# A change to a kernel

A Trainium2 kernel in raw Bass. Each change is traced through the code before it is run; then its result is given, and at the end why.

## The inputs

The reference program's inputs, by name, type and shape:

~~~text
x: float32 [8, 256, 512]
ctx_2048: float32 [8, 256, 512]
mask_BxS2_bk0: bool [8, 256]
g_xattn: float32 [2]
g_ffn: float32 [2]
L0_xattn_QW: float32 [256, 256]
L0_xattn_Qb: float32 [256]
L0_xattn_KW: float32 [256, 256]
L0_xattn_Kb: float32 [256]
L0_xattn_VW: float32 [256, 256]
L0_xattn_Vb: float32 [256]
L0_ffn_gate_weight: float32 [32, 512]
L0_ffn_gate_up_proj: float32 [32, 384, 512]
L0_ffn_down_proj: float32 [32, 512, 192]
L0_ffn_similarity: float32 [32, 32]
L1_ffn_gate_w: float32 [512, 8]
L1_ffn_w1: float32 [8, 512, 256]
L1_ffn_b1: float32 [8, 256]
L1_ffn_w2: float32 [8, 256, 512]
L1_ffn_b2: float32 [8, 512]
L1_ffn_shared_w1: float32 [512, 512]
L1_ffn_shared_b1: float32 [512]
L1_ffn_shared_w2: float32 [512, 512]
L1_ffn_shared_b2: float32 [512]
~~~

## The kernel

This version passes the check below. Parts that the changes do not touch are left out, as marked.

~~~python
import concourse.bass as bass
from concourse import mybir
from concourse.alu_op_type import AluOpType as ALU
from contextlib import ExitStack
F32 = mybir.dt.float32
F16 = mybir.dt.float16
BF16 = mybir.dt.bfloat16
I32 = mybir.dt.int32
U32 = mybir.dt.uint32
U8 = mybir.dt.uint8
ACT = mybir.ActivationFunctionType
AX = mybir.AxisListType
P = 128
NB, S, L = 8, 256, 512
T = NB * S // P
TB = S // P
KC = L // P
EPS = 1e-5
QT = L // P
E0, TOPK, PRIM, F0 = 32, 8, 4, 192
FH = F0 // 2
THRESHOLD = 0.5
ROW = L + E0
# ... lines 24 to 27 left out
NONE = 4096
def at(i, per, k):
    return i * per + k
def flamingo_kernel(nc, x, ctx, ctx_t, mask, gains, w_qkv, b_qkv, gate0, sim, w_up, w_down,
                    gate1, w1, b1, w2, b2, sw1, sb1, sw2, sb2, out):
    es = ExitStack()
    with es:
        def sb(name, shape, dt=F32):
            return es.enter_context(nc.sbuf_tensor(name, shape, dt))
        def sem(name):
            return es.enter_context(nc.semaphore(name))
        x_v = x.rearrange("n (j p) l -> p (n j) l", p=P)
        out_v = out.rearrange("n (j p) l -> p (n j) l", p=P)
        def dram(name, shape):
            return nc.dram_tensor(name, shape, F32, kind="Internal").ap()
# ... lines 43 to 49 left out
        bank = [es.enter_context(nc.psum_tensor(f"bank{i}", [P, 512], F32)) for i in range(8)]
        X = sb("X", [P, T, L])
        XL = sb("XL", [P, T, L])
        xl_flat = XL[:].rearrange("p t l -> p (t l)")
        big = sb("big", [P, 2 * QT * L])
        ident = sb("ident", [P, P])
        eps_t = sb("eps_t", [P, 1])
        gain_in = sb("gain_in", [P, 4])
# ... lines 58 to 61 left out
        W = sb("W", [P, 3, TB, S])
        WB = sb("WB", [P, 3, TB])
        vbg = sb("vbg", [P, TB])
        qkv = sb("qkv", [P, 4 * TB * L])
        qT, kT, C = (qkv[:, k * TB * L:(k + 1) * TB * L].rearrange("p (j l) -> p j l", j=TB) for k in (0, 1, 3))
        v = qkv[:, 2 * TB * L:3 * TB * L].rearrange("p (j e) -> p j e", j=QT)
        attn = big[:, 0:QT * L].rearrange("p (j l) -> p j l", j=QT)
        attnT = big[:, QT * L:].rearrange("p (j l) -> p j l", j=QT)
        negmax = sb("negmax", [P, QT])
        sumexp = sb("sumexp", [P, QT])
        rsum = sb("rsum", [P, QT])
        XN = [sb(f"XN{b}", [P, L]) for b in range(2)]
        XT = [sb(f"XT{b}", [P, KC, P]) for b in range(2)]
        gate0_sb = sb("gate0_sb", [P, KC, E0])
        gate1_sb = sb("gate1_sb", [P, KC, E1])
        simd = sb("simd", [P, P])
        below = sb("below", [P, P], BF16)
        ones_b = sb("ones_b", [P, P], BF16)
        iota_e = sb("iota_e", [P, E0])
        iota_p = sb("iota_p", [P, P, TOPK], F16)
        iota_g = sb("iota_g", [P, G0 + 2, TOPK], F16)
        ones_e = sb("ones_e", [P, E0])
        token1 = sb("token1", [P, T])
        lg = sb("lg", [P, T, E0])
        e32 = sb("e32", [P, T, E0])
        v8 = sb("v8", [P, T, TOPK])
# ... lines 88 to 116 left out
        ended = sb("ended", [E0, G0 + 2], BF16)
# ... lines 118 to 121 left out
        tab = [sb(f"tab{k}", [1, G0 + 2], I32) for k in range(2)]
# ... lines 123 to 125 left out
        XG = [sb(f"XG{b}", [P, ROW]) for b in range(2)]
        gi = [sb(f"gi{b}", [P, 1], I32) for b in range(2)]
        si = [sb(f"si{b}", [P, 1], I32) for b in range(2)]
        XE = sb("XE", [P, KC, P])
# ... lines 130 to 139 left out
        hm = sb("hm", [P, 512])
        hT = sb("hT", [P, KC, P])
        Y = [sb(f"Y{b}", [P, L]) for b in range(2)]
        cw = [sb(f"cw{b}", [P, 1]) for b in range(2)]
        cbuf = sb("cbuf", [P, 2 * TB * L + 2 * KC * S])
        C4 = cbuf[:, 0:2 * TB * L].rearrange("p (b j l) -> p b j l", b=2, j=TB)
        CT = cbuf[:, 2 * TB * L:].rearrange("p (b c m) -> p b c m", b=2, c=KC)
        w1_sb = cbuf[:, 0:2 * KC * F1].rearrange("p (b c f) -> p b c f", b=2, c=KC)
        w2_sb = cbuf[:, 2 * KC * F1:].rearrange("p (b k l) -> p b k l", b=2, k=2)
        mask_u = sb("mask_u", [P, NB, S], U8)
        mmul = qkv[:, 0:NB * S].rearrange("p (n m) -> p n m", n=NB)
        madd = qkv[:, NB * S:].rearrange("p (n m) -> p n m", n=NB)
        vgain = sb("vgain", [P, NB])
        XT4 = big[:, 0:KC * S].rearrange("p (c s) -> p c s", c=KC)
        sc4, attn4, attnT4 = (big[:, KC * S + k * TB * S:KC * S + (k + 1) * TB * S].rearrange("p (j m) -> p j m", j=TB)
                              for k in range(3))
        negmax4 = sb("negmax4", [P, TB])
        sumexp4 = sb("sumexp4", [P, TB])
        rsum4 = sb("rsum4", [P, TB])
        class Log:
            def __init__(self, eng, name):
                self.eng, self.sem, self.n = eng, sem(name), 0
            def __call__(self, ins):
                ins.then_inc(self.sem, 1)
                self.n += 1
            def wait(self):
                self.eng.wait_ge(self.sem, self.n)
# ... lines 167 to 176 left out
        vb_added = sem("vb_added")
        qk_mm, v_mm, s_mm, t_mm, a_mm = (sem(f"{k}_mm") for k in "qk v s t a".split())
        act1 = sem("act1")
        max_ready = sem("max_ready")
        rsum_ok = sem("rsum_ok")
        attn_ready = sem("attn_ready")
        dve1 = sem("dve1")
        st_ok = [sem(f"st_ok{k}") for k in range(4)]
        mv_ok = [sem(f"mv_ok{k}") for k in range(4)]
        x_st = sem("x_st")
        xn2, tr2, xt2, lg2 = sem("xn2"), sem("tr2"), sem("xt2"), sem("lg2")
        row0_st = sem("row0_st")
        exp_in, exp_ok = sem("exp_in"), sem("exp_ok")
        hot_ok, hotT, hotT_ok, simr = sem("hot_ok"), sem("hotT"), sem("hotT_ok"), sem("simr")
        comb_ok = sem("comb_ok")
        comb_st = sem("comb_st")
        chosen_ok, pos_mm = sem("chosen_ok"), sem("pos_mm")
        simr_ok = sem("simr_ok")
        hots_ok = [sem(f"hots_ok{m}") for m in range(2)]
        hots_scaled = [sem(f"hots_scaled{m}") for m in range(2)]
        hots_mm = [sem(f"hots_mm{m}") for m in range(2)]
        ended_ok, tab_mm = sem("ended_ok"), sem("tab_mm")
        lg_ok = sem("lg_ok")
        tab_ok = [sem(f"tab_ok{m}") for m in range(2)]
        lst_ok = sem("lst_ok")
        gathers_begun, adds_begun, pool_done, all_stored = (
            sem(k) for k in "gathers_begun adds_begun pool_done all_stored".split())
        mask_ok, vgain_ok = sem("mask_ok"), sem("vgain_ok")
        c4_in = [sem(f"c4_in{b}") for b in range(2)]
        x3_in = [sem(f"x3_in{q}") for q in range(4)]
        (xn4, x4_mm, xt4, s4_mm, sc_ok, max4, exp4, t4_mm, at4, rs4_ok, r4_mm, dve4) = (
            sem(k) for k in "xn4 x4_mm xt4 s4_mm sc_ok max4 exp4 t4_mm at4 rs4_ok r4_mm dve4".split())
        s_in, b_in, xn5, sb2_ok, sb2_added, yb_ok = (sem(k) for k in "s_in b_in xn5 sb2_ok sb2_added yb_ok".split())
        row1_st = [sem(f"row1_st{b}") for b in range(2)]
        out_st = [sem(f"out_st{b}") for b in range(2)]
        def expert_sems(m, names):
            return {n: sem(f"{n}{m}") for n in names.split()}
        per_tile = "tr_mm xe_ready up_mm hm_ready ht_mm ht_ready down_mm y_ready "
        sparse = per_tile + "wload_a wload_b weights_ready gath_a gath_b gi_ok si_ok cw_ok scattered "
        M0 = expert_sems("0", sparse + "act_ready")
        M1 = expert_sems("1", sparse + "pre_ok")
        MS = expert_sems("_shared", per_tile + "pre_ok")
# ... lines 219 to 224 left out
        def pairs_of(eng, m, gmax):
            return eng.value_load(pairs_i[m][0:1, 0:1], min_val=0, max_val=gmax // 2 - 3) + 3
        @block.sync
        def _(sp):
            def context(n):
                return ctx[bass.ds(n, 1), :, :].rearrange("a (j p) l -> p (a j) l", p=P)
            for q in range(4):
                sp.dma_start(X[:, 4 * q:4 * q + 4, :], x_v[:, 4 * q:4 * q + 4, :]).then_inc(x_in[q], 16)
                if q == 0:
# ... lines 234 to 236 left out
                    sp.dma_start(C, context(0)).then_inc(ctx_in, 16)
            sp.dma_start(gate0_sb[:], gate0).then_inc(r_in, 16)
            sp.dma_start(gate1_sb[:], gate1).then_inc(r_in, 16)
            sp.wait_ge(const_ok, 4)
# ... lines 241 to 250 left out
            for q in range(4):
                sp.wait_ge(xn2, 4 * q + 4)
                sp.dma_start(rows0_v[:, 4 * q:4 * q + 4, 0:L], XL[:, 4 * q:4 * q + 4, :]).then_inc(row0_st, 16)
            sp.wait_ge(comb_ok, 1)
            sp.dma_start(rows0_v[:, :, L:ROW], comb[:]).then_inc(comb_st, 16)
            def load_weights(M, m, n_experts, load):
                def one(e, b, wait):
                    if wait is not None:
                        sp.wait_ge(M["down_mm"], wait)
                    load(e, b, (M["wload_a"], M["wload_b"])[b])
# ... lines 261 to 272 left out
            def load0(e, b, s):
                sp.dma_start(wup[:, b:b + 1, :, :], w_up[bass.ds(e, 1), :, :, :].rearrange("e p c f -> p e c f")).then_inc(s, 16)
                sp.dma_start(wdn[0:FH, b:b + 1, :, :], w_down[bass.ds(e, 1), :, :, :].rearrange("e p k l -> p e k l")).then_inc(s, 16)
            sp.wait_ge(tab_ok[0], 1)
            load_weights(M0, 0, E0, load0)
            def load_ctx4(n, b):
                sp.dma_start(C4[:, b, :, :], context(n)).then_inc(c4_in[b], 16)
                sp.dma_start(CT[:, b:b + 1, :, :], ctx_t[bass.ds(n, 1), :, :, :].rearrange("a p c m -> p a c m")).then_inc(c4_in[b], 16)
# ... lines 281 to 296 left out
            def store_row1(t, b, n):
                sp.wait_ge(xn5, n)
                sp.dma_start(rows1_v[:, bass.ds(t, 1), 0:L],
                             XN[b][:].rearrange("p (a l) -> p a l", a=1)).then_inc(row1_st[b], 16)
            def store_out(t, b, n):
                sp.wait_ge(MS["y_ready"], n)
                sp.dma_start(out_v[:, bass.ds(t, 1), :],
                             Y[b][:].rearrange("p (a l) -> p a l", a=1)).then_inc(out_st[b], 16)
# ... lines 305 to 314 left out
            def load1(e, b, s):
                sp.dma_start(w1_sb[:, b:b + 1, :, :], w1[bass.ds(e, 1), :, :, :].rearrange("e p c f -> p e c f")).then_inc(s, 16)
                sp.dma_start(w2_sb[:, b:b + 1, :, :], w2[bass.ds(e, 1), :, :, :].rearrange("e p k l -> p e k l")).then_inc(s, 16)
# ... lines 318 to 328 left out
        def _(pool):
            pool.memset(ident[:], 0.0).then_inc(const_ok, 1)
            pool.memset(eps_t[:], EPS).then_inc(const_ok, 1)
            pool.memset(ones_b[:], 1.0).then_inc(const_ok, 1)
            pool.memset(simd[:], 0.0).then_inc(const_ok, 1)
            pool.memset(below[:], 1.0).then_inc(const_ok, 1)
# ... lines 335 to 362 left out
            pool.wait_ge(vgain_ok, 1)
            pool.tensor_scalar(mmul, mmul, float(L) ** -0.5, None, ALU.mult).then_inc(mask_ok, 1)
            def experts(M, m, width, rows, dest, gmax):
                pool.wait_ge(lst_ok, m + 1)
                gath = (M["gath_a"], M["gath_b"])
                def gather(g, b, count):
                    pool.tensor_copy(gi[b][:], lst_i[m][:, bass.ds(g, 1)]).then_inc(M["gi_ok"], 1)
                    pool.wait_ge(M["gi_ok"], count)
                    pool.sem_inc(gathers_begun, 1)
                    pool.indirect_dma_start(out=XG[b][:, 0:width], out_offset=None, in_=rows,
                                            in_offset=bass.IndirectOffsetOnAxis(ap=gi[b][:, 0:1], axis=0),
                                            bounds_check=NB * S - 1, oob_is_err=False).then_inc(gath[b], 16)
# ... lines 375 to 377 left out
                def take(g, b, n):
                    pool.wait_ge(M["tr_mm"], n)
                    pool.wait_ge(M["cw_ok"], n)
                    gather(g + 2, b, n + 2)
                def add(g, b, n, added):
                    if added is not None:
                        pool.wait_ge(M["scattered"], added)
                    pool.tensor_copy(si[b][:], lst_i[m][:, bass.ds(g, 1)]).then_inc(M["si_ok"], 1)
                    pool.wait_ge(M["si_ok"], n)
                    pool.wait_ge(M["y_ready"], n + 2)
                    pool.sem_inc(adds_begun, 1)
                    pool.indirect_dma_start(out=dest, out_offset=bass.IndirectOffsetOnAxis(ap=si[b][:, 0:1], axis=0),
                                            in_=Y[b][:], in_offset=None, bounds_check=NB * S - 1,
                                            oob_is_err=False, compute_op=ALU.add).then_inc(M["scattered"], 16)
# ... lines 392 to 403 left out
                for b in range(2):
                    pool.wait_ge(gath[b], at(pairs, 16, 16))
                pool.sem_inc(pool_done, 1)
            pool.wait_ge(row0_st, 16 * 4)
            pool.wait_ge(comb_st, 16)
            pool.wait_ge(x_st, 16 * NB)
            experts(M0, 0, ROW, rows0_d, x2_d, G0)
            pool.wait_ge(sb2_ok, 1)
            with pool.Fori(0, T) as t:
                pool.wait_ge(xn5, at(t, 1, 1))
                pool.tensor_tensor(X[:, bass.ds(t, 1), :], X[:, bass.ds(t, 1), :],
# ... lines 415 to 421 left out
        def _(act):
            act.wait_ge(w_in, 48)
            act.activation(gain[:], gain_in[:], ACT.Tanh).then_inc(gain_ok, 1)
            act.wait_ge(gain_ok, 1)
            act.activation(vbg[:], WB[:, 2, :], ACT.Copy, scale=gain[:, 0:1]).then_inc(vbg_ok, 1)
            act.wait_ge(const_ok, 2)
            def roots(k, lo, hi, count):
                act.wait_ge(mv_ok[k], count)
                act.activation(rstd[k][:, lo:hi, :], mv[k][:, lo:hi, 1:2], ACT.Sqrt,
                               bias=eps_t[:, 0:1]).then_inc(std_ok[k], 1)
            for q in range(4):
                roots(0, 4 * q, 4 * q + 4, 4 * q + 4)
            def project(n):
                for j in range(4):
                    act.wait_ge(qk_mm, at(n, 4, j + 1))
                    dst, b = (qT, 0) if j < 2 else (kT, 1)
                    act.activation(dst[:, j % 2, :], bank[j][:], ACT.Identity,
                                   bias=WB[:, b, j % 2:j % 2 + 1]).then_inc(act1, 1)
            def values(n):
                for j in range(2):
                    act.wait_ge(v_mm, at(n, 2, j + 1))
                    act.activation(v[:, 2 * j:2 * j + 2, :], bank[2 + j][:].rearrange("p (a e) -> p a e", a=2),
                                   ACT.Copy).then_inc(act1, 1)
            def exps(n):
                for j in range(QT):
                    act.wait_ge(max_ready, at(n, QT, j + 1))
                    act.activation(attn[:, j, :], bank[4 + j][:], ACT.Exp, bias=negmax[:, j:j + 1],
                                   accum_out=sumexp[:, j:j + 1]).then_inc(act1, 1)
            project(0)
            values(0)
            exps(0)
            with act.Fori(0, NB - 1) as i:
                project(i + 1)
                values(i + 1)
                exps(i + 1)
            roots(1, 0, T, T)
            def evac2(b, n):
                act.wait_ge(tr2, n)
                act.activation(XT[b][:], bank[b][:].rearrange("p (c q) -> p c q", c=KC), ACT.Copy).then_inc(xt2, 1)
            def evac_logits2(t, b, n):
                act.wait_ge(lg2, n)
                act.activation(lg[:, bass.ds(t, 1), :], bank[4 + b][:, 0:E0].rearrange("p (a e) -> p a e", a=1),
                               ACT.Copy).then_inc(lg_ok, 1)
            act.sem_inc(lg_ok, 2)
            evac2(0, 1)
            with act.Fori(0, T // 2 - 1) as i:
                evac2(1, at(i, 2, 2))
                evac_logits2(i * 2, 0, at(i, 2, 1))
                evac2(0, at(i, 2, 3))
                evac_logits2(i * 2 + 1, 1, at(i, 2, 2))
            evac2(1, T)
            evac_logits2(T - 2, 0, T - 1)
            evac_logits2(T - 1, 1, T)
            act.wait_ge(row0_st, 16 * 4)
            act.wait_ge(exp_in, 2)
            act.activation(e32[:], e32[:], ACT.Exp).then_inc(exp_ok, 1)
            act.activation(e8[:], e8[:], ACT.Exp).then_inc(exp_ok, 1)
            for q in range(4):
                act.wait_ge(hotT, q + 1)
                act.activation(hotT_sb[:, 4 * q:4 * q + 4, :], bank[q][:].rearrange("p (t q) -> p t q", t=4),
                               ACT.Copy).then_inc(hotT_ok, 1)
            for q in range(4):
                act.wait_ge(simr, q + 1)
                act.activation(simr_sb[:, 4 * q:4 * q + 4, :, :],
                               bank[4 + q][:].rearrange("p (t j e) -> p t j e", t=4, j=4),
                               ACT.Copy).then_inc(simr_ok, 1)
            def scale_places(m, K):
                with act.Fori(0, T // 2) as i:
                    for b in range(2):
                        act.wait_ge(hots_ok[m], at(i, 4, 2 * b + 1))
                        act.activation(hot_p[b][:, :, 0:K], hot_p[b][:, :, 0:K], ACT.Copy,
                                       scale=token1[:, bass.ds(i * 2 + b, 1)]).then_inc(hots_scaled[m], 1)
            scale_places(0, TOPK)
            def take_rows(M, n):
                act.wait_ge(M["tr_mm"], n)
                act.activation(XE[:], bank[0][:].rearrange("p (c q) -> p c q", c=KC), ACT.Copy).then_inc(M["xe_ready"], 1)
            def silu(g1):
                act.wait_ge(M0["up_mm"], g1)
                act.activation(sg[:, 0:F0], bank[1][:, 0:F0], ACT.Silu).then_inc(M0["act_ready"], 1)
# ... lines 501 to 511 left out
            def evac4(n):
                for j in range(TB):
                    act.wait_ge(x4_mm, at(n, 2, j + 1))
                    act.activation(XT4[:, :, j * P:(j + 1) * P], bank[j][:].rearrange("p (c q) -> p c q", c=KC),
                                   ACT.Copy).then_inc(xt4, 1)
            def evac_attn4(n):
                act.wait_ge(t4_mm, at(n, 1, 1))
                act.activation(attnT4, bank[2][:].rearrange("p (m s) -> p m s", m=2), ACT.Copy).then_inc(at4, 1)
            def exps4(n):
                for j in range(TB):
                    act.wait_ge(max4, at(n, 2, j + 1))
                    act.activation(attn4[:, j, :], sc4[:, j, :], ACT.Exp, bias=negmax4[:, j:j + 1],
                                   accum_out=sumexp4[:, j:j + 1]).then_inc(exp4, 1)
# ... lines 525 to 533 left out
            def gelu(M, g1, width):
                act.wait_ge(M["pre_ok"], g1)
                act.activation(hm[:, 0:width], sg[:, 0:width], ACT.Gelu).then_inc(M["hm_ready"], 1)
# ... lines 537 to 558 left out
        def _(pe):
            def project(n):
                pe.wait_ge(ctx_in, at(n, 16, 16))
                pe.wait_ge(xl_ready, at(n, 2, 2))
                for j in range(4):
                    w, e = j // 2, j % 2
                    for d in range(TB):
                        rhs = XL[:, bass.ds(n * TB + d, 1), :] if w == 0 else C[:, d, :]
                        mm = pe.matmul(bank[j][:], W[:, w, d, e * P:(e + 1) * P], rhs,
                                       start=(d == 0), stop=(d == TB - 1))
                    mm.then_inc(qk_mm, 1)
            def values(n):
                pe.wait_ge(act1, at(n, 10, 4))
                for lt in range(QT):
                    for d in range(TB):
                        mm = pe.matmul(bank[2 + lt // 2][:, (lt % 2) * S:(lt % 2 + 1) * S],
                                       C[:, d, lt * P:(lt + 1) * P], W[:, 2, d, :],
                                       start=(d == 0), stop=(d == TB - 1))
                    if lt % 2:
                        mm.then_inc(v_mm, 1)
            def scores(n, first):
                for j in range(QT):
                    if not first:
                        pe.wait_ge(dve1, at(n - 1, 6, 6 + j + 1))
                    for e in range(TB):
                        mm = pe.matmul(bank[4 + j][:], qT[:, e, j * P:(j + 1) * P], kT[:, e, :],
                                       start=(e == 0), stop=(e == TB - 1))
                    mm.then_inc(s_mm, 1)
            def transposes(n):
                for j in range(QT):
                    pe.wait_ge(attn_ready, at(n, QT, j + 1))
                    for k in range(QT):
                        mm = pe.transpose(bank[4 + j][:, k * P:(k + 1) * P], attn[:, j, k * P:(k + 1) * P],
                                          ident[:])
                    mm.then_inc(t_mm, 1)
            def apply(n):
                pe.wait_ge(dve1, at(n, 6, 6 + 4))
                for d in range(TB):
                    for k in range(QT):
                        mm = pe.matmul(bank[d][:], v[:, k, d * P:(d + 1) * P], attnT[:, k, :],
                                       start=(k == 0), stop=(k == QT - 1))
                    mm.then_inc(a_mm, 1)
# ... lines 601 to 603 left out
            values(0)
            scores(0, True)
            with pe.Fori(0, NB - 1) as i:
                pe.wait_ge(dve1, at(i, 6, 6))
                pe.wait_ge(act1, at(i, 10, 6))
# ... lines 609 to 613 left out
                scores(i + 1, False)
            transposes(NB - 1)
            pe.wait_ge(dve1, 6 * NB)
            pe.wait_ge(act1, 10 * NB)
            apply(NB - 1)
            def transpose_tile(dst, src, done):
                for c in range(KC):
                    mm = pe.transpose(dst[:, c * P:(c + 1) * P], src[:, c * P:(c + 1) * P], ident[:])
                mm.then_inc(done, 1)
            def tr(t, b, n):
                pe.wait_ge(xn2, n)
                for c in range(KC):
                    mm = pe.transpose(bank[b][:, c * P:(c + 1) * P], XL[:, t, c * P:(c + 1) * P], ident[:])
                mm.then_inc(tr2, 1)
            def logits(b, n):
                pe.wait_ge(xt2, n)
                pe.wait_ge(lg_ok, n)
                for c in range(KC):
                    mm = pe.matmul(bank[4 + b][:, 0:E0], XT[b][:, c, :], gate0_sb[:, c, :],
                                   start=(c == 0), stop=(c == KC - 1))
                mm.then_inc(lg2, 1)
            pe.wait_ge(r_in, 32)
            pe.wait_ge(dve1, 6 * NB + 6)
            tr(0, 0, 1)
            for t in range(T):
                if t + 1 < T:
                    tr(t + 1, (t + 1) % 2, t + 2)
                logits(t % 2, t + 1)
            for t in range(T):
                if t % 4 == 0:
                    pe.wait_ge(hot_ok, t // 4 + 1)
                mm = pe.transpose(bank[t // 4][:, (t % 4) * P:(t % 4 + 1) * P],
                                  hot[:, t, PRIM:TOPK, :].rearrange("p k e -> p (k e)"), ident[:])
                if t % 4 == 3:
                    mm.then_inc(hotT, 1)
            pe.wait_ge(const_ok, 16)
            for t in range(T):
                if t % 4 == 0:
                    pe.wait_ge(hotT_ok, t // 4 + 1)
                mm = pe.matmul(bank[4 + t // 4][:, (t % 4) * P:(t % 4 + 1) * P], hotT_sb[:, t, :], simd[:],
                               start=True, stop=True)
                if t % 4 == 3:
                    mm.then_inc(simr, 1)
            def positions(m, E):
                pe.wait_ge(chosen_ok, m + 1)
                ch = chosen[:, :, 0:E]
                out_pos = bank[0][:, 0:T * E].rearrange("p (t e) -> p t e", t=T)
                pe.matmul(out_pos, below[:], ch, start=True, stop=False)
                for t in range(T - 1):
                    later = T - 1 - t
                    pe.matmul(out_pos[:, t + 1:T, :], ones_b[:],
                              ch[:, t:t + 1, :].to_broadcast([P, later, E]), start=False, stop=False)
                pe.matmul(out_pos, zero_g[:, 0:P], ch, start=False, stop=True)
                for t in range(T):
                    mm = pe.matmul(bank[1][:, 0:E], ones_b[:], ch[:, t, :], start=(t == 0), stop=(t == T - 1))
                mm.then_inc(pos_mm, 1)
            def lists(m, E, K, G):
                pe.wait_ge(ended_ok, m + 1)
                pe.matmul(bank[3][0:1, 0:G + 2], ones_b[0:E, 0:1], ended[0:E, 0:G + 2], start=True,
                          stop=True).then_inc(tab_mm, 1)
                dst = bank[2][:, 0:G + 2]
                pe.sem_inc(hots_mm[m], 2)
                pe.matmul(dst, iota_p[:, :, 0], zero_g[:, 0:G + 2], start=True, stop=False)
                with pe.Fori(0, T // 2) as i:
                    for b in range(2):
                        pe.wait_ge(hots_ok[m], at(i, 4, 2 * b + 2))
                        pe.wait_ge(hots_scaled[m], at(i, 2, b + 1))
                        for k in range(K):
                            mm = pe.matmul(dst, hot_p[b][:, :, k], hot_g[b][:, 0:G + 2, k], start=False, stop=False)
                        mm.then_inc(hots_mm[m], 1)
                pe.matmul(dst, iota_p[:, :, 0], zero_g[:, 0:G + 2], start=False, stop=True).then_inc(hots_mm[m], 1)
            positions(0, E0)
            lists(0, E0, TOPK, G0)
            def down(M, b, ready, free, chunks, size, wd, last_wait):
                pe.wait_ge(M["ht_ready"], ready)
                pe.wait_ge(M["y_ready"], free)
                for k in range(chunks):
                    mm = pe.matmul(bank[3 + b][:], hT[0:size, k, :], wd(k), start=(k == 0), stop=(k == chunks - 1))
                mm.then_inc(M["down_mm"], 1)
            def hidden_transposes(M, n, chunks, size):
                pe.wait_ge(M["hm_ready"], n)
                for k in range(chunks):
                    mm = pe.transpose(bank[2][0:size, k * P:(k + 1) * P], hm[:, k * size:(k + 1) * size], ident[:])
                mm.then_inc(M["ht_mm"], 1)
            def experts(M, m, wu, wd, width, size, gmax):
# ... lines 699 to 702 left out
                def expert_of(g):
                    return pe.value_load(tab[m][0:1, bass.ds(g, 1)], min_val=0, max_val=31)
                def tr(b, n):
                    pe.wait_ge(gath[b], n)
                    transpose_tile(bank[0], XG[b], M["tr_mm"])
                def place(w, e, k):
                    p = bass.ds((e % 2), 1)
                    return w[0:size if w is wd else P, p, k, :]
                def tile(g, b, gcount, i, first, last):
                    e = expert_of(g)
                    pe.wait_ge(M["weights_ready"], e + 1)
                    pe.wait_ge(M["xe_ready"], g + 1)
                    for c in range(KC):
                        mm = pe.matmul(bank[1][:, 0:width], XE[:, c, :], place(wu, e, c), start=(c == 0), stop=(c == KC - 1))
                    mm.then_inc(M["up_mm"], 1)
                    if not last:
                        tr(1 - b, gcount)
                    if not first:
                        ed = expert_of(g - 1)
                        down(M, 1 - b, g, g, 2, size, lambda k: place(wd, ed, k), None)
                    hidden_transposes(M, g + 1, 2, size)
# ... lines 724 to 735 left out
            def tr4(n):
                pe.wait_ge(xn4, at(n, 2, 2))
                for j in range(TB):
                    transpose_tile(bank[j], XN[j], x4_mm)
            def scores4(n, b, cin):
                pe.wait_ge(c4_in[b], cin) if b is not None else None
                pe.wait_ge(xt4, at(n, 2, 2))
                for j in range(TB):
                    for c in range(KC):
                        mm = pe.matmul(bank[5 + j][:, 0:S], XT4[:, c, j * P:(j + 1) * P], CT[:, b, c, :],
                                       start=(c == 0), stop=(c == KC - 1))
                    mm.then_inc(s4_mm, 1)
            def attn_transposes4(n):
                pe.wait_ge(exp4, at(n, 2, 2))
                for j in range(TB):
                    for k in range(2):
                        mm = pe.transpose(bank[2][:, k * S + j * P:k * S + (j + 1) * P],
                                          attn4[:, j, k * P:(k + 1) * P], ident[:])
                mm.then_inc(t4_mm, 1)
            def read4(n, b):
                pe.wait_ge(at4, at(n, 1, 1))
                for j in range(TB):
                    for k in range(2):
                        mm = pe.matmul(bank[3 + j][:], attnT4[:, k, j * P:(j + 1) * P], C4[:, b, k, :],
                                       start=(k == 0), stop=(k == 1))
                    mm.then_inc(r4_mm, 1)
# ... lines 762 to 764 left out
            def step4(n, b, cin):
                tr4(n + 1)
                attn_transposes4(n)
                pe.wait_ge(dve4, at(n, 2, 2))
                read4(n, b)
                scores4(n + 1, 1 - b, cin)
# ... lines 771 to 779 left out
            def tr5(b, n):
                pe.wait_ge(xn5, n)
                transpose_tile(bank[0], XN[b], MS["tr_mm"])
# ... lines 783 to 808 left out
        def _(dve):
# ... lines 810 to 813 left out
            def tile_stats(k, t):
                dve.bn_stats(stats[:, bass.ds(t, 1), :], X[:, bass.ds(t, 1), :]).then_inc(st_ok[k], 1)
            def moments(k, lo, hi):
                dve.wait_ge(st_ok[k], hi)
                for t in range(lo, hi):
                    dve.bn_aggr(mv[k][:, t, :], stats[:, t, :]).then_inc(mv_ok[k], 1)
            def inverse(k, lo, hi, n):
                dve.wait_ge(std_ok[k], n)
                dve.reciprocal(rstd[k][:, lo:hi, :], rstd[k][:, lo:hi, :]).then_inc(rstd_ok[k], 1)
                dve.wait_ge(rstd_ok[k], n)
            def norm(k, dst, t, done):
                dve.tensor_scalar(dst, X[:, bass.ds(t, 1), :], mv[k][:, bass.ds(t, 1), 0:1], rstd[k][:, bass.ds(t, 1), 0:1],
                                  ALU.subtract, ALU.mult).then_inc(done, 1)
# ... lines 827 to 835 left out
            def softmax(n):
                def scale(j):
                    dve.wait_ge(act1, at(n, 10, 7 + j))
                    dve.reciprocal(rsum[:, j:j + 1], sumexp[:, j:j + 1]).then_inc(rsum_ok, 1)
                    dve.wait_ge(rsum_ok, at(n, QT, j + 1))
                    dve.tensor_scalar(attn[:, j, :], attn[:, j, :], rsum[:, j:j + 1], None,
                                      ALU.mult).then_inc(attn_ready, 1)
                for j in range(QT):
                    dve.wait_ge(s_mm, at(n, QT, j + 1))
                    dve.tensor_reduce(negmax[:, j:j + 1], bank[4 + j][:], AX.X, ALU.max,
                                      negate=True).then_inc(max_ready, 1)
                    if j:
                        scale(j - 1)
                scale(QT - 1)
            def outputs(n):
                for j in range(QT):
                    dve.wait_ge(t_mm, at(n, QT, j + 1))
                    dve.tensor_copy(attnT[:, :, j * P:(j + 1) * P],
                                    bank[4 + j][:].rearrange("p (k q) -> p k q", k=QT)).then_inc(dve1, 1)
                for d in range(TB):
                    dve.wait_ge(a_mm, at(n, 2, d + 1))
                    dve.wait_ge(vb_added, at(n, 2, d + 1))
                    xt = X[:, bass.ds(n * TB + d, 1), :]
                    dve.scalar_tensor_tensor(out=xt, in0=bank[d][:].rearrange("p (a l) -> p a l", a=1),
                                             scalar=gain[:, 0:1], in1=xt, op0=ALU.mult, op1=ALU.add).then_inc(dve1, 1)
            def row_stats(k, n, d, own, count):
                dve.wait_ge(own, count)
                tile_stats(k, n * TB + d)
# ... lines 864 to 874 left out
            def xn_tile(k, t, b, done, free_mm, count, stored, scount):
                if free_mm is not None:
                    dve.wait_ge(free_mm, count)
                if stored is not None:
                    dve.wait_ge(stored, scount)
                norm(k, XN[b][:].rearrange("p (a l) -> p a l", a=1), t, done)
            dve.wait_ge(mv_ok[1], T)
            for t in range(T):
                norm(1, XL[:, t:t + 1, :], t, xn2)
            R = Log(dve, "routing_steps")
            def run(ins):
                R(ins)
                R.wait()
# ... lines 888 to 891 left out
            def last(ap, n):
                return ap.unsqueeze(len(ap.shape)).to_broadcast(list(ap.shape) + [n])
            def third(ap, n):
                s = list(ap.shape)
                return ap.unsqueeze(2).to_broadcast([s[0], s[1], n, s[2]])
            dve.wait_ge(const_ok, 15)
            top = v8[:, :, 0:1]
            for q in range(4):
                ts = range(4 * q, 4 * q + 4)
                dve.wait_ge(lg_ok, 2 + 4 * q + 4)
                for t in ts:
                    R(dve.max(v8[:, t, :], lg[:, t, :]))
                R.wait()
                for t in ts:
                    R(dve.max_index(i8[:, t, :], v8[:, t, :], lg[:, t, :]))
                if q == 3:
                    dve.tensor_tensor(e32[:], lg[:], top.to_broadcast([P, T, E0]), ALU.subtract).then_inc(exp_in, 1)
                    dve.tensor_tensor(e8[:], v8[:], top.to_broadcast([P, T, TOPK]), ALU.subtract).then_inc(exp_in, 1)
                R.wait()
# ... lines 911 to 943 left out
            def dispatch(m, E, K, G, hots, room):
# ... lines 945 to 952 left out
                ci, tl, cum, bs = cnt_i[:, 0:E], tiles[:, 0:E], tiles_cum[:, 0:E], base[:, 0:E]
                run(dve.tensor_scalar(ci, bank[1][:, 0:E], float(P - 1), None, ALU.add))
                run(dve.tensor_scalar(ci, ci, 7, None, ALU.arith_shift_right))
                run(dve.tensor_copy(tl, ci))
                run(dve.tensor_tensor_scan(cum, ones_e[:, 0:E], tl, 0.0, ALU.mult, ALU.add))
                run(dve.tensor_tensor(cum_diag[0:E, 0:E], cum[0:E, :], ident[0:E, 0:E], ALU.mult))
                run(dve.tensor_reduce(cum_col[0:E, :], cum_diag[0:E, 0:E], AX.X, ALU.add))
                dve.tensor_scalar(ended[0:E, 0:G + 2], iota_g[0:E, 0:G + 2, 0], cum_col[0:E, 0:1], None,
                                  ALU.is_ge).then_inc(ended_ok, 1)
                run(dve.tensor_scalar(done_i[m][:, 0:E], cum[0:1, :], 1.0, None, ALU.add))
                run(dve.tensor_scalar(pairs_i[m][:], cum[0:1, E - 1:E], 1.0, None, ALU.add))
                run(dve.tensor_scalar(pairs_i[m][:], pairs_i[m][:], 1, None, ALU.arith_shift_right))
                run(dve.tensor_copy(pairs_f[:], pairs_i[m][:]))
                run(dve.tensor_scalar(pairs_i[m][:], pairs_f[:], -3.0, 0.0, ALU.add, ALU.max))
                run(dve.tensor_tensor(bs, cum, tl, ALU.subtract))
                run(dve.tensor_scalar(bs, bs, float(P), None, ALU.mult))
                g = gp[:, :, 0:E]
                run(dve.tensor_tensor(g, bank[0][:, 0:T * E].rearrange("p (t e) -> p t e", t=T),
                                      bs.unsqueeze(1).to_broadcast([P, T, E]), ALU.add))
                run(dve.tensor_tensor(room, hots, third(g, K), ALU.mult))
                dve.wait_ge(tab_mm, m + 1)
                dve.tensor_scalar(tab[m][:, 0:G + 2], bank[3][0:1, 0:G + 2], float(E - 1), None,
                                  ALU.min).then_inc(tab_ok[m], 1)
                s, a = slot[:, :, 0:K], act8[:, :, 0:K]
                run(dve.tensor_reduce(s, room, AX.X, ALU.add))
                run(dve.tensor_scalar(s, s, 1.0, None, ALU.add))
                run(dve.tensor_tensor(s, s, a, ALU.mult))
                run(dve.tensor_scalar(slot_i[:, :, 0:K], s, -1.0, None, ALU.add))
                run(dve.tensor_scalar(part_i[:, :, 0:K], slot_i[:, :, 0:K], P - 1, None, ALU.bitwise_and))
                run(dve.tensor_scalar(slot_i[:, :, 0:K], slot_i[:, :, 0:K], 7, None, ALU.arith_shift_right))
                run(dve.tensor_copy(slot_p[:, :, 0:K], part_i[:, :, 0:K]))
                run(dve.tensor_copy(slot_g[:, :, 0:K], slot_i[:, :, 0:K]))
                with dve.Fori(0, T // 2) as i:
                    for b in range(2):
                        dve.wait_ge(hots_mm[m], at(i, 2, b + 1))
                        for dst, numbers, slots, n in ((hot_p[b], iota_p, slot_p, P), (hot_g[b], iota_g, slot_g, G + 2)):
                            dve.tensor_tensor(dst[:, 0:n, 0:K], numbers[:, 0:n, 0:K],
                                              slots[:, bass.ds(i * 2 + b, 1), 0:K].to_broadcast([P, n, K]),
                                              ALU.is_equal).then_inc(hots_ok[m], 1)
                dve.wait_ge(hots_mm[m], T + 3)
                run(dve.tensor_copy(lst[:, 0:G + 2], bank[2][:, 0:G + 2]))
                run(dve.tensor_scalar(lst2[:, 0:G + 2], lst[:, 0:G + 2], 0.0, float(NONE), ALU.is_equal, ALU.mult))
                dve.scalar_tensor_tensor(out=lst_i[m][:, 0:G + 2], in0=lst[:, 0:G + 2], scalar=-1.0, in1=lst2[:, 0:G + 2],
                                         op0=ALU.add, op1=ALU.add).then_inc(lst_ok, 1)
            dispatch(0, E0, TOPK, G0, hot, wide)
            def hidden_out(M, n, chunks, size):
                dve.wait_ge(M["ht_mm"], n)
                dve.tensor_copy(hT[0:size, 0:chunks, :],
                                bank[2][0:size, 0:chunks * P].rearrange("p (k q) -> p k q", k=chunks)).then_inc(M["ht_ready"], 1)
            def experts(M, m, gmax, size, middle, weighted, n_e, needs_expert):
                pairs = pairs_of(dve, m, gmax)
                gath = (M["gath_a"], M["gath_b"])
                def expert_of(g):
                    return dve.value_load(tab[m][0:1, bass.ds(g, 1)], min_val=0, max_val=n_e - 1)
                def y(g, b, early):
                    ed = expert_of(g) if needs_expert else None
                    dve.wait_ge(M["down_mm"], g + 2)
                    dve.wait_ge(M["cw_ok"], g + 1)
                    if not early:
                        dve.wait_ge(M["scattered"], g * 16 - 16)
                    weighted(g, b, ed)
                def weights(g, b, gcount):
                    e = expert_of(g)
                    dve.wait_ge(gath[b], gcount)
                    dve.wait_ge(M["y_ready"], g + 1)
                    dve.tensor_copy(cw[b][:], XG[b][:, bass.ds(e + L, 1)]).then_inc(M["cw_ok"], 1)
                def tile(g, b, ahead, early=False, first=False):
                    middle(g, expert_of(g) if needs_expert else None)
                    if not first:
                        y(g - 1, 1 - b, early)
                    if ahead is not None:
                        weights(g + 1, 1 - b, ahead)
                    hidden_out(M, g + 1, 2, size)
# ... lines 1026 to 1035 left out
            def middle0(g, e):
                dve.wait_ge(M0["act_ready"], g + 1)
                dve.tensor_tensor(hm[:, 0:F0], bank[1][:, F0:2 * F0], sg[:, 0:F0], ALU.mult).then_inc(M0["hm_ready"], 1)
            def weighted0(g, b, ed):
                dve.tensor_scalar(Y[b][:], bank[3 + b][:], cw[b][:, 0:1], None, ALU.mult).then_inc(M0["y_ready"], 1)
            dve.wait_ge(lst_ok, 1)
            experts(M0, 0, G0, FH, middle0, weighted0, E0, False)
            def stats3(quarters):
                for q in quarters:
                    dve.wait_ge(x3_in[q], 16)
                    for t in range(4 * q, 4 * q + 4):
                        tile_stats(2, t)
                moments(2, 4 * quarters[0], 4 * q + 4)
# ... lines 1049 to 1053 left out
            def norm4(n):
                for j in range(TB):
                    norm(2, XN[j][:].rearrange("p (a l) -> p a l", a=1), n * TB + j, xn4)
            def softmax4(n):
                for j in range(TB):
                    dve.wait_ge(s4_mm, at(n, 2, j + 1))
                    dve.tensor_tensor(sc4[:, j:j + 1, :], bank[5 + j][:, 0:S].rearrange("p (a m) -> p a m", a=1),
                                      mmul[:, bass.ds(n, 1), :], ALU.mult).then_inc(sc_ok, 1)
                    dve.wait_ge(sc_ok, at(n, 4, 2 * j + 1))
                    dve.tensor_tensor(sc4[:, j:j + 1, :], sc4[:, j:j + 1, :], madd[:, bass.ds(n, 1), :],
                                      ALU.add).then_inc(sc_ok, 1)
                    dve.wait_ge(sc_ok, at(n, 4, 2 * j + 2))
                    dve.tensor_reduce(negmax4[:, j:j + 1], sc4[:, j, :], AX.X, ALU.max, negate=True).then_inc(max4, 1)
            def read_out4(n):
                dve.wait_ge(exp4, at(n, 2, 2))
                dve.reciprocal(rsum4[:], sumexp4[:]).then_inc(rs4_ok, 1)
                dve.wait_ge(rs4_ok, at(n, 2, 1))
                dve.tensor_scalar(rsum4[:], rsum4[:], vgain[:, bass.ds(n, 1)], None, ALU.mult).then_inc(rs4_ok, 1)
                dve.wait_ge(rs4_ok, at(n, 2, 2))
                for j in range(TB):
                    dve.wait_ge(r4_mm, at(n, 2, j + 1))
                    xt = X[:, bass.ds(n * TB + j, 1), :]
                    dve.scalar_tensor_tensor(out=xt, in0=bank[3 + j][:].rearrange("p (a l) -> p a l", a=1),
                                             scalar=rsum4[:, j:j + 1], in1=xt, op0=ALU.mult, op1=ALU.add).then_inc(dve4, 1)
            def stats4(n):
                for j in range(TB):
                    row_stats(3, n, j, dve4, at(n, 2, 2 + j + 1))
# ... lines 1081 to 1104 left out
            def y5_tile(g, b, free):
                dve.wait_ge(MS["down_mm"], g + 1)
                dve.wait_ge(sb2_added, g + 1)
                if free is not None:
                    dve.wait_ge(out_st[b], free)
                a1 = "p (a l) -> p a l"
                dve.scalar_tensor_tensor(out=Y[b][:].rearrange(a1, a=1), in0=bank[3 + b][:].rearrange(a1, a=1),
                                         scalar=gain[:, 3:4], in1=X[:, bass.ds(g, 1), :], op0=ALU.mult,
                                         op1=ALU.add).then_inc(MS["y_ready"], 1)
            def tile5(g, b, ahead, first, free):
                dve.wait_ge(MS["up_mm"], g + 1)
                dve.tensor_tensor(sg[:], bank[1][:], sb1_bc, ALU.add).then_inc(MS["pre_ok"], 1)
                if ahead is not None:
                    xn_tile(3, g + 2, b, xn5, MS["tr_mm"], g + 1, row1_st[b], ahead)
                if not first:
                    y5_tile(g - 1, 1 - b, free)
                hidden_out(MS, g + 1, KC, P)
# ... lines 1122 to 1154 left out
            def middle1(g, e):
                dve.wait_ge(M1["up_mm"], g + 1)
                dve.tensor_tensor(sg[:, 0:F1].rearrange("p (a f) -> p a f", a=1),
                                  bank[1][:, 0:F1].rearrange("p (a f) -> p a f", a=1),
                                  b1_bc[:, bass.ds(e, 1), :], ALU.add).then_inc(M1["pre_ok"], 1)
            def weighted1(g, b, ed):
                a1 = "p (a l) -> p a l"
                dve.tensor_tensor(Y[b][:].rearrange(a1, a=1), bank[3 + b][:].rearrange(a1, a=1),
                                  b2_bc[:, bass.ds(ed, 1), :], ALU.add).then_inc(yb_ok, 1)
                dve.wait_ge(yb_ok, g + 1)
                dve.tensor_scalar(Y[b][:], Y[b][:], cw[b][:, 0:1], None, ALU.mult).then_inc(M1["y_ready"], 1)
# ... lines 1166 to 1168 left out
def kernel(**inputs):
# ... lines 1170 to 1173 left out
    def chunks(a, n):
        return a.reshape(n, a.shape[0] // n, a.shape[1]).transpose(1, 0, 2)
# ... lines 1176 to 1194 left out
    aps = {k: nc.dram_tensor(k, v.shape, _mybir.dt.from_np(v.dtype), kind="ExternalInput").ap() for k, v in arrays.items()}
    aps["out"] = nc.dram_tensor("out", (NB, S, L), F32, kind="ExternalOutput").ap()
# ... lines 1197 to 1200 left out
~~~

## The check

Each version is built for the chip and then run in the instruction-level simulator with its race detector on. The run must end, and the outputs must be finite and agree with the reference within bounds. A version can fail by a data race, a semaphore race, a deadlock, NaN or inf, wrong values, a read of memory that it has not written, or a refusal by the build. The simulator fills memory that was never written with NaN and refuses most reads of bytes that still belong to an earlier tile.

## Change 1, to the kernel above

~~~diff
--- before.py
+++ after.py
@@ -71,7 +71,6 @@
         sumexp = sb("sumexp", [P, QT])
         rsum = sb("rsum", [P, QT])
         XN = [sb(f"XN{b}", [P, L]) for b in range(2)]
-        XT = [sb(f"XT{b}", [P, KC, P]) for b in range(2)]
         gate0_sb = sb("gate0_sb", [P, KC, E0])
         gate1_sb = sb("gate1_sb", [P, KC, E1])
         simd = sb("simd", [P, P])
@@ -146,6 +145,8 @@
         CT = cbuf[:, 2 * TB * L:].rearrange("p (b c m) -> p b c m", b=2, c=KC)
         w1_sb = cbuf[:, 0:2 * KC * F1].rearrange("p (b c f) -> p b c f", b=2, c=KC)
         w2_sb = cbuf[:, 2 * KC * F1:].rearrange("p (b k l) -> p b k l", b=2, k=2)
+        XT2 = cbuf[:].rearrange("p (b c q) -> p b c q", b=2, c=KC)
+        lgT = [t[0:E0].rearrange("p c q -> p (c q)") for t in (XE, hT)]
         mask_u = sb("mask_u", [P, NB, S], U8)
         mmul = qkv[:, 0:NB * S].rearrange("p (n m) -> p n m", n=NB)
         madd = qkv[:, NB * S:].rearrange("p (n m) -> p n m", n=NB)
@@ -184,7 +185,7 @@
         st_ok = [sem(f"st_ok{k}") for k in range(4)]
         mv_ok = [sem(f"mv_ok{k}") for k in range(4)]
         x_st = sem("x_st")
-        xn2, tr2, xt2, lg2 = sem("xn2"), sem("tr2"), sem("xt2"), sem("lg2")
+        xn2, tr2, xt2, lgT_mm, lgT_ok, lg_mm = (sem(k) for k in "xn2 tr2 xt2 lgT_mm lgT_ok lg_mm".split())
         row0_st = sem("row0_st")
         exp_in, exp_ok = sem("exp_in"), sem("exp_ok")
         hot_ok, hotT, hotT_ok, simr = sem("hot_ok"), sem("hotT"), sem("hotT_ok"), sem("simr")
@@ -196,7 +197,6 @@
         hots_scaled = [sem(f"hots_scaled{m}") for m in range(2)]
         hots_mm = [sem(f"hots_mm{m}") for m in range(2)]
         ended_ok, tab_mm = sem("ended_ok"), sem("tab_mm")
-        lg_ok = sem("lg_ok")
         tab_ok = [sem(f"tab_ok{m}") for m in range(2)]
         lst_ok = sem("lst_ok")
         gathers_begun, adds_begun, pool_done, all_stored = (
@@ -429,8 +429,6 @@
                 act.wait_ge(mv_ok[k], count)
                 act.activation(rstd[k][:, lo:hi, :], mv[k][:, lo:hi, 1:2], ACT.Sqrt,
                                bias=eps_t[:, 0:1]).then_inc(std_ok[k], 1)
-            for q in range(4):
-                roots(0, 4 * q, 4 * q + 4, 4 * q + 4)
             def project(n):
                 for j in range(4):
                     act.wait_ge(qk_mm, at(n, 4, j + 1))
@@ -447,7 +445,10 @@
                     act.wait_ge(max_ready, at(n, QT, j + 1))
                     act.activation(attn[:, j, :], bank[4 + j][:], ACT.Exp, bias=negmax[:, j:j + 1],
                                    accum_out=sumexp[:, j:j + 1]).then_inc(act1, 1)
+            roots(0, 0, 4, 4)
             project(0)
+            for q in range(1, 4):
+                roots(0, 4 * q, 4 * q + 4, 4 * q + 4)
             values(0)
             exps(0)
             with act.Fori(0, NB - 1) as i:
@@ -455,23 +456,21 @@
                 values(i + 1)
                 exps(i + 1)
             roots(1, 0, T, T)
-            def evac2(b, n):
-                act.wait_ge(tr2, n)
-                act.activation(XT[b][:], bank[b][:].rearrange("p (c q) -> p c q", c=KC), ACT.Copy).then_inc(xt2, 1)
-            def evac_logits2(t, b, n):
-                act.wait_ge(lg2, n)
-                act.activation(lg[:, bass.ds(t, 1), :], bank[4 + b][:, 0:E0].rearrange("p (a e) -> p a e", a=1),
-                               ACT.Copy).then_inc(lg_ok, 1)
-            act.sem_inc(lg_ok, 2)
-            evac2(0, 1)
-            with act.Fori(0, T // 2 - 1) as i:
-                evac2(1, at(i, 2, 2))
-                evac_logits2(i * 2, 0, at(i, 2, 1))
-                evac2(0, at(i, 2, 3))
-                evac_logits2(i * 2 + 1, 1, at(i, 2, 2))
-            evac2(1, T)
-            evac_logits2(T - 2, 0, T - 1)
-            evac_logits2(T - 1, 1, T)
+            def evac_logits(m, E, dst, q_dst):
+                def tile(t):
+                    q, j = t // 4, t % 4
+                    act.wait_ge(tr2, m * T + t + 1)
+                    act.activation(q_dst(q)[:, :, j * P:(j + 1) * P], bank[t % 2][:].rearrange("p (c q) -> p c q", c=KC),
+                                   ACT.Copy).then_inc(xt2, 1)
+                def four_logits(q):
+                    act.wait_ge(lgT_mm, m * 4 + q + 1)
+                    act.activation(dst[q % 2][0:E, :], bank[6][0:E, :], ACT.Copy).then_inc(lgT_ok, 1)
+                for t in range(T):
+                    tile(t)
+                    if t % 4 == 3 and t > 3:
+                        four_logits(t // 4 - 1)
+                four_logits(3)
+            evac_logits(0, E0, lgT, lambda q: XT2[:, q % 2])
             act.wait_ge(row0_st, 16 * 4)
             act.wait_ge(exp_in, 2)
             act.activation(e32[:], e32[:], ACT.Exp).then_inc(exp_ok, 1)
@@ -620,25 +619,36 @@
                 for c in range(KC):
                     mm = pe.transpose(dst[:, c * P:(c + 1) * P], src[:, c * P:(c + 1) * P], ident[:])
                 mm.then_inc(done, 1)
-            def tr(t, b, n):
-                pe.wait_ge(xn2, n)
-                for c in range(KC):
-                    mm = pe.transpose(bank[b][:, c * P:(c + 1) * P], XL[:, t, c * P:(c + 1) * P], ident[:])
-                mm.then_inc(tr2, 1)
-            def logits(b, n):
-                pe.wait_ge(xt2, n)
-                pe.wait_ge(lg_ok, n)
-                for c in range(KC):
-                    mm = pe.matmul(bank[4 + b][:, 0:E0], XT[b][:, c, :], gate0_sb[:, c, :],
-                                   start=(c == 0), stop=(c == KC - 1))
-                mm.then_inc(lg2, 1)
+            def tile_logits(m, E, gate, src, src_ok, xt_of):
+                def tr(t):
+                    pe.wait_ge(src_ok, t + 1)
+                    pe.wait_ge(xt2, m * T + t - 1) if m * T + t > 1 else None
+                    for c in range(KC):
+                        mm = pe.transpose(bank[t % 2][:, c * P:(c + 1) * P], src(t)[:, c * P:(c + 1) * P], ident[:])
+                    mm.then_inc(tr2, 1)
+                def logits(q):
+                    pe.wait_ge(xt2, m * T + 4 * q + 4)
+                    pe.wait_ge(lgT_ok, m * 4 + q) if m * 4 + q else None
+                    for c in range(KC):
+                        mm = pe.matmul(bank[6][0:E, :], gate[:, c, :], xt_of(q)[:, c, :],
+                                       start=(c == 0), stop=(c == KC - 1))
+                    mm.then_inc(lgT_mm, 1)
+                def back(q):
+                    pe.wait_ge(lgT_ok, m * 4 + q + 1)
+                    for j in range(4):
+                        mm = pe.transpose(bank[7][:, (4 * q + j) * E:(4 * q + j + 1) * E],
+                                          lgT[q % 2][0:E, j * P:(j + 1) * P], ident[0:E, 0:E])
+                    mm.then_inc(lg_mm, 1)
+                for q in range(4):
+                    for t in range(4 * q, 4 * q + 4):
+                        tr(t)
+                    if q:
+                        back(q - 1)
+                    logits(q)
+                back(3)
             pe.wait_ge(r_in, 32)
             pe.wait_ge(dve1, 6 * NB + 6)
-            tr(0, 0, 1)
-            for t in range(T):
-                if t + 1 < T:
-                    tr(t + 1, (t + 1) % 2, t + 2)
-                logits(t % 2, t + 1)
+            tile_logits(0, E0, gate0_sb, lambda t: XL[:, t, :], xn2, lambda q: XT2[:, q % 2])
             for t in range(T):
                 if t % 4 == 0:
                     pe.wait_ge(hot_ok, t // 4 + 1)
@@ -669,7 +679,7 @@
                 mm.then_inc(pos_mm, 1)
             def lists(m, E, K, G):
                 pe.wait_ge(ended_ok, m + 1)
-                pe.matmul(bank[3][0:1, 0:G + 2], ones_b[0:E, 0:1], ended[0:E, 0:G + 2], start=True,
+                pe.matmul(bank[7][0:1, 0:G + 2], ones_b[0:E, 0:1], ended[0:E, 0:G + 2], start=True,
                           stop=True).then_inc(tab_mm, 1)
                 dst = bank[2][:, 0:G + 2]
                 pe.sem_inc(hots_mm[m], 2)
@@ -898,7 +908,9 @@
             top = v8[:, :, 0:1]
             for q in range(4):
                 ts = range(4 * q, 4 * q + 4)
-                dve.wait_ge(lg_ok, 2 + 4 * q + 4)
+                dve.wait_ge(lg_mm, q + 1)
+                run(dve.tensor_copy(lg[:, 4 * q:4 * q + 4, :],
+                                    bank[7][:, q * P:(q + 1) * P].rearrange("p (t e) -> p t e", t=4)))
                 for t in ts:
                     R(dve.max(v8[:, t, :], lg[:, t, :]))
                 R.wait()
@@ -971,7 +983,7 @@
                                       bs.unsqueeze(1).to_broadcast([P, T, E]), ALU.add))
                 run(dve.tensor_tensor(room, hots, third(g, K), ALU.mult))
                 dve.wait_ge(tab_mm, m + 1)
-                dve.tensor_scalar(tab[m][:, 0:G + 2], bank[3][0:1, 0:G + 2], float(E - 1), None,
+                dve.tensor_scalar(tab[m][:, 0:G + 2], bank[7][0:1, 0:G + 2], float(E - 1), None,
                                   ALU.min).then_inc(tab_ok[m], 1)
                 s, a = slot[:, :, 0:K], act8[:, :, 0:K]
                 run(dve.tensor_reduce(s, room, AX.X, ALU.add))
~~~

### Trace

1. The diff, in order.
 - `XT` (two [P,4,128]) is removed.
 - `XT2` views `cbuf` as [P,2,4,512]. `lgT` views partitions 0-31 of `XE` and `hT` as [32,512].
 - Semaphores `lg2` and `lg_ok` go; `lgT_mm`, `lgT_ok` and `lg_mm` come.
 - ACT: `roots(0,...)` for quarters 1 to 3 moves behind `project(0)`.
 - ACT: `evac_logits` replaces `evac2` and `evac_logits2`, reading banks 0, 1 and 6.
 - PE: `tile_logits` replaces `tr` and `logits`, writing banks 0, 1, 6 and 7.
 - PE: the `lists` table product goes to bank 7 instead of 3.
 - DVE: a copy from bank 7 to `lg` per quarter; the table is read from bank 7.

2. Shapes. `cbuf` has 2*2*512 + 2*4*256 = 4096 columns, and 4096/(2*4) = 512, so `XT2[:, q % 2]` is [P,4,512]. `XE` and `hT` hold 4*128 = 512 columns. The logits product has stationary `gate[:, c, :]` [128,32] and moving [128,512], giving [32,512] fp32, exactly one bank of 2 KiB. `back` transposes a [32,128] input with `ident[0:E, 0:E]` into [128,32]; sixteen of them fill 16*32 = 512 columns of bank 7. Each operand is in the memory its engine may use.

3. Does the move of `roots` block? `project(0)` on ACT waits `qk_mm` 1. PE `project(0)` needs `xl_ready` 2, the norms of tiles 0 and 1, which need `rstd` from quarter 0. `roots(0, 0, 4, 4)` still precedes. The DVE order around `inverse` is in lines left out; the printed `inverse(k, lo, hi, n)` works by quarter, so a cycle is not shown.

4. Semaphores on the first trip. PE issues tr 0 and 1 freely; tr(2) waits `xt2` 1, tr(3) waits 2. ACT tile 0 waits `tr2` 1, and so on to `xt2` 4. `logits(0)` waits `xt2` 4 and makes `lgT_mm` 1. PE tr(4) to tr(7) wait 3 to 6. ACT finishes tile 7, then `four_logits(0)` waits `lgT_mm` 1 and makes `lgT_ok` 1. `back(0)` waits that, makes `lg_mm` 1; `logits(1)` waits `xt2` 8 and `lgT_ok` 1.

5. Middle and last trips. In q=2, PE runs tr(8) to tr(11), `back(1)` on `lgT_ok` 2, `logits(2)` on `xt2` 12. ACT reaches `four_logits(1)` after tile 11, on `lgT_mm` 2, already issued. At the end ACT runs tile 15, `four_logits(2)` on 3, `four_logits(3)` on 4. PE runs `back(2)` on 3, `logits(3)` on `xt2` 16, `back(3)` on 4. No cycle.

6. Is `XT2[0]` overwritten while `logits(0)` reads it? The next writer is ACT tile 8, behind `four_logits(0)` in ACT's queue, which waited `lgT_mm` 1. Tile 12 is likewise behind `four_logits(1)`. Closed.

7. Is `lgT[0]` overwritten too soon? `four_logits(2)` waits `lgT_mm` 3, raised by `logits(2)`, which follows `back(0)` on PE. The Trainium skill, TensorE page, says matmuls complete in program order. `four_logits(3)` against `back(1)` has the same shape, with `logits(3)` behind `back(2)`. Closed. Later writers of `XE` (`take_rows`) and `hT` (`hidden_out`) wait on PE work far behind `back(3)`.

8. `cbuf` against later loads: `load_ctx4` is defined behind `sp.wait_ge(tab_ok[0], 1)`, which follows all routing. Its calls are left out, yet come after that wait.

9. Banks 0, 1 and 6. `pe.wait_ge(dve1, 6 * NB + 6)` frees the attention banks. tr(t) waits `xt2` t-1, so the read of tile t-2 has ended. `logits(q)` waits `lgT_ok` q before rewriting bank 6. The `hot` transposes into banks 0 and 1 follow `logits(3)`, which waited `xt2` 16; the `simr` write of bank 6 follows `back(3)`, which waited `lgT_ok` 4.

10. Bank 7, shared by all four quarters. PE `back(0)` writes columns 0-127, then raises `lg_mm` to 1. DVE does `dve.wait_ge(lg_mm, q + 1)` and reads `bank[7][:, q * P:(q + 1) * P]` across 128 partitions. PE `back(1)` writes columns 128-255 of the same bank on the same partitions. What orders it behind the DVE read of quarter 0?

11. PE's waits from `back(0)` to `back(1)` are `xt2` 8, `lgT_ok` 1, `src_ok` (`xn2`) 9 to 12, `xt2` 7 to 10 and `lgT_ok` 2. `xt2` and `lgT_ok` come from ACT; ACT waits only `tr2` and `lgT_mm`, both from PE. `xn2` comes from the DVE norms, all issued before the routing loop. So no wait leads back from the copy into `lg` to PE. `back(2)` against the copy of quarter 1, and `back(3)` against that of quarter 2, stand the same way.

12. Do disjoint columns close it? By bytes, yes. The skill's PSUM page says a TensorE write and a VectorE read in one bank and quadrant collide even at disjoint columns, and that guarding must go by bank and quadrant. Correct values are not enough. The DVE also performs `max`, `max_index` and further steps per quarter, so its copy can slide into a later `back`. The replaced code read `bank[4 + b]` under `pe.wait_ge(lg_ok, n)`, with a two-bank rotation; that guard is gone.

13. Could the flags of the transposes hurt the values? Clearing `has_written` leaves data in place, and each transpose writes its columns once, so the logits stay right.

14. Bank 7 later: the `simr` product for t=12 waits `hotT_ok` 4, thus `hotT` 4, thus PE past `hot_ok` 4. The lines raising `hot_ok` are left out, but the last follows the routing of quarter 3, hence every copy. For `lists`, `ended_ok` comes from `dispatch`, partly left out, after `simr_sb` is needed. For m=1 the lines just ahead of `lists` are left out.

15. DVE copy into `lg`: `run` waits before `max` reads, and e32 at q=3 reads all four quarters after their copies. Closed.

16. Weighing: values, counts and reuse of `XT2` and `lgT` hold. One certain lack of ordering stands: `back(q + 1)` against the DVE read of quarter q in bank 7. It is a bank conflict of PE write and DVE read, not a byte overlap, so a byte-only detector would miss it. The forecast is a reported race there, with a pass as the alternative.

Verdict before the run: it fails with a data race (chance of passing: 36 in 100).

### Result

The version failed with a data race.

~~~text
PsumBankConflict: PSUM bank conflict (core 0): PE WRITE(bank7) and the earlier DVE READ(bank7) both use PSUM bank 7, partitions 0-31, and nothing orders them: the earlier instruction is DVE instruction #248 and engine PE is only synchronized with DVE instructions through #241.
Prior Instruction I-3084 : DVE TensorCopy wait:S[lg_mm]>=1 out=[dt.float32@lg_set:[[512, 128], [1, 128]]] in=[dt.float32@bank7_set:[[512, 128], [1, 128]]]  update:S[routing_steps]++1
Current Instruction I-1522 :  PE Matmult wait:S[lgT_ok]>=2 out=[dt.float32@bank7_set+128:[[512, 128], [1, 32]]] in=[dt.float32@ident_set:[[128, 32], [1, 32]], dt.float32@hT_set:[[512, 32], [1, 128]]] start_tensor_calc=True stop_tensor_calc=True is_transpose=True tile_size=(32, 128) tile_position=(0, 0) 
~~~

## Trying a fix

Steps 10 to 12 found it: I-1522 is the first transpose of `back(1)`, after `lgT_ok` 2, and I-3084, DVE #248, is the copy of quarter 0; PE knows DVE only through #241. `back(q)` needs a wait on the copy of quarter q-1.

~~~diff
--- before.py
+++ after.py
@@ -186,5 +186,5 @@
         mv_ok = [sem(f"mv_ok{k}") for k in range(4)]
         x_st = sem("x_st")
-        xn2, tr2, xt2, lgT_mm, lgT_ok, lg_mm = (sem(k) for k in "xn2 tr2 xt2 lgT_mm lgT_ok lg_mm".split())
+        xn2, tr2, xt2, lgT_mm, lgT_ok, lg_mm, lg_ok = (sem(k) for k in "xn2 tr2 xt2 lgT_mm lgT_ok lg_mm lg_ok".split())
         row0_st = sem("row0_st")
         exp_in, exp_ok = sem("exp_in"), sem("exp_ok")
@@ -636,4 +636,5 @@
                 def back(q):
                     pe.wait_ge(lgT_ok, m * 4 + q + 1)
+                    pe.wait_ge(lg_ok, m * 4 + q) if m * 4 + q else None
                     for j in range(4):
                         mm = pe.transpose(bank[7][:, (4 * q + j) * E:(4 * q + j + 1) * E],
@@ -910,6 +911,7 @@
                 ts = range(4 * q, 4 * q + 4)
                 dve.wait_ge(lg_mm, q + 1)
-                run(dve.tensor_copy(lg[:, 4 * q:4 * q + 4, :],
-                                    bank[7][:, q * P:(q + 1) * P].rearrange("p (t e) -> p t e", t=4)))
+                dve.tensor_copy(lg[:, 4 * q:4 * q + 4, :],
+                                bank[7][:, q * P:(q + 1) * P].rearrange("p (t e) -> p t e", t=4)).then_inc(lg_ok, 1)
+                dve.wait_ge(lg_ok, q + 1)
                 for t in ts:
                     R(dve.max(v8[:, t, :], lg[:, t, :]))
~~~

`back(q)` now waits for q completed copies, so all three pairs in bank 7 are ordered, and DVE still waits for its copy before `max`. Copy q-1 needs only `lg_mm` q from `back(q - 1)`, so the printed lines form no cycle. The risks are a wait on PE in the left-out routing lines, the one added semaphore, and a hidden conflict where the table now uses bank 7; a pass is more likely. Chance of passing: 85 in 100.

The patched version passed the check.

The pass confirms that `lg_ok` orders the three pairs in bank 7 and adds no cycle; the patched version was not run on a chip. It cures the fault and gives up the overlap of a `back` with the previous quarter's copy. Waiting `lg_mm` 4 before every copy would be another place. The forecast's "needs only `lg_mm` q" is too narrow: `const_ok` 15 and earlier DVE work also precede the copy.

## Why change 1 failed

The deciding rule, from the PSUM page of the Trainium skill, goes by bank and quadrant: a TensorE write and a VectorE read need an order between them even where their columns are disjoint. Before the change VectorE did not read the logits from PSUM: ACT drained `bank[4 + b]`, and `pe.wait_ge(lg_ok, n)` held each logits product behind ACT's read of the same bank two tiles earlier.

If the accesses overlap in time on a chip, the run goes wrong: the page reports `PSUM_COLLISION`, status 1004 and wrong read data for TensorE write against VectorE read, disjoint columns included. How often they would overlap in this kernel was not measured.

The trace in hindsight. The forecast was right. Steps 10 to 12 decided it, and they hold. Step 16's doubt about a byte-only detector is settled by the message, which goes by bank and partitions. Steps 3, 8 and 14 leaned on left-out lines (the DVE order around `inverse`, the `load_ctx4` calls, the raising of `hot_ok`, the lines ahead of `lists` for m=1); the patched version's pass shows no fault there in the simulator. The later pairs of step 11, `back(2)` and `back(3)` against the copies of quarters 1 and 2, were not reached by the message; in the patched version the same wait on `lg_ok` orders them.

To carry over. When a change packs several TensorE outputs into one PSUM bank that VectorE or ScalarE drains piece by piece, look for an order between each read and every write of another piece in that bank and quadrant. Either may come first, and the order may run through other engines; disjoint columns do not replace it.
